# A change to a kernel

A Trainium2 kernel in raw Bass. Each change is traced through the code before it is run; then its result is given, and at the end why.

## The inputs

From the reference program:

~~~python
kernel_name = 'mk_conv_preact_d4_conv_nhwc16_r4_50ad56'
~~~

The reference program's inputs, by name, type and shape:

~~~text
x: float32 [4, 128, 128, 16]
L0_conv_h0: float32 [16, 16, 1, 1]
L0_conv_numerators: float32 [4, 16, 16, 8, 8]
L0_conv_denumerator: float32 [16, 16, 8, 8]
L1_conv_Wq: float32 [8, 8, 16, 4096]
L1_conv_bq: float32 [4096]
L1_conv_Wk: float32 [8, 8, 16, 4096]
L1_conv_bk: float32 [4096]
L1_conv_Wv: float32 [8, 8, 16, 4096]
L1_conv_bv: float32 [4096]
L1_conv_ln_scale: float32 [16]
L1_conv_ln_bias: float32 [16]
L1_conv_Wout: float32 [8, 8, 64, 1024]
L1_conv_bout: float32 [1024]
L2_conv_filters: float32 [3, 3, 16, 16]
L2_conv_bias: float32 [16]
L3_conv_h0: float32 [16, 16, 1, 1]
L3_conv_numerators: float32 [4, 16, 16, 8, 8]
L3_conv_denumerator: float32 [16, 16, 8, 8]
~~~

## The kernel

This version passes the check below. Parts that the changes do not touch are left out, as marked.

~~~python
from contextlib import ExitStack
import numpy as np
import concourse.bass as bass
from concourse import mybir
ALU = mybir.AluOpType
ACT = mybir.ActivationFunctionType
AX = mybir.AxisListType
F32 = mybir.dt.float32
def allocators(nc, ctx, prefix):
    sems = []
    def clear():
        nc.clear_and_free_semaphores(sems)
        nc.all_engine_barrier()
    ctx.callback(clear)
    def sb(name, shape, dt=F32):
        return ctx.enter_context(nc.sbuf_tensor(prefix + name, shape, dt))
    def ps(name, shape):
        return ctx.enter_context(nc.psum_tensor(prefix + name, shape, F32))
    def sem(name):
        sems.append(nc.alloc_semaphore(name=prefix + name))
        return sems[-1]
    return sb, ps, sem
L, FW, B, C = 128, 64, 4, 16
LAGS = 4
HALF = L // 2
ROW = 2 * (HALF + LAGS)
def dft_tables():
# ... lines 28 to 42 stand in the diff
    s = np.arange(FW, dtype=f64)
    fwd = np.zeros((2, L, 2, FW))
    fwd[0, :, 0], fwd[0, :, 1] = np.cos(tau * np.outer(n, s) / L), -np.sin(tau * np.outer(n, s) / L)
    fwd[0, :, 1, 0] = (-1.0) ** n
    odd = tau * np.outer(n, 2 * s + 1) / (2 * L)
    fwd[1, :, 0], fwd[1, :, 1] = np.cos(odd), -np.sin(odd)
    back = np.zeros((2, FW, L))
    back[0], back[1] = 2 * np.cos(tau * np.outer(s, n) / L) / L, -2 * np.sin(tau * np.outer(s, n) / L) / L
    back[0, 0], back[1, 0] = 1.0 / L, (-1.0) ** n / L
    back = back.reshape(L, L)
    respread = np.zeros((L, 2, FW, 2))
    for c in range(2):
        for k in range(FW):
            respread[c * FW + k, 0, k, c] = 1.0
    respread[:, 1] = (back @ fwd[1].reshape(L, 2 * FW)).reshape(L, 2, FW).transpose(0, 2, 1)
    respread = respread.reshape(L, L // 4, 4, 2).transpose(0, 1, 3, 2)
    inv = np.zeros((2, FW, 2, L))
    for par in range(2):
        a = tau * np.outer(2 * s + par, n) / (2 * L)
        inv[0, :, par], inv[1, :, par] = np.cos(a) / L, -np.sin(a) / L
# ... lines 63 to 69 stand in the diff
def patch_tables():
    f64 = np.float64
    u, v = np.repeat(np.arange(8), 8), np.tile(np.arange(8), 8)
    real = [(a, b) for a in (0, 4) for b in (0, 4)]
    pairs = [(a, b) for a in range(8) for b in range(8) if (a, b) not in real and (a, b) < ((-a) % 8, (-b) % 8)]
    ang = lambda fs: 2 * np.pi * np.array([[(a * x + b * y) / 8 for a, b in fs] for x, y in zip(u, v)], dtype=f64)
    cx, rl = ang(pairs), ang(real)
    re, im = np.cos(cx), -np.sin(cx)
    q = np.concatenate([re, im, re, im, np.cos(rl), np.zeros((64, 4))], 1)
    k = np.concatenate([re, im, im, re, np.cos(rl), np.zeros((64, 4))], 1)
    co, si = 2 * np.cos(cx).T / 64, -2 * np.sin(cx).T / 64
    back = np.concatenate([co, -co, si, si, np.cos(rl).T / 64, np.zeros((4, 64))])
    two = np.zeros((2, 2, 128, 2, 128))
    for n, m in enumerate((q, k)):
        for d in range(2):
            two[n, 0, 64 * d:64 * d + 64, d] = m
    pix, grp = np.arange(128) % 64, np.arange(128) % 16 // 2
    return {
        "patch_q": two[0, 0].reshape(128, 256), "patch_k": two[1, 0].reshape(128, 256), "patch_back": back,
        "over_dims": (pix[:, None] == pix) / 16.0, "average_groups": (grp[:, None] == grp) / 256.0,
        "average": np.full((128, 128), 1 / 256), "ident": np.eye(128),
    }
R32 = mybir.dt.float32r
GROUPS = L // 4
def split_high(eng, out, src):
    return eng.activation(out, src, ACT.Copy)
def split_low(eng, out, src, high):
    return eng.tensor_tensor(out, src, high.bitcast(F32), ALU.subtract)
def split_product(pe, out, w, x, first, last):
    pe.matmul(out, w[0], x[0], start=first, stop=False)
    pe.matmul(out, w[0], x[1], start=False, stop=False)
# ... lines 101 to 136 stand in the diff
        prod_ready, num_ready, quot_ready = sem("prod_ready"), sem("num_ready"), sem("quot_ready")
        spec_ready, mid_ready, lags_high, lags_low = sem("spec_ready"), sem("mid_ready"), sem("lags_high"), sem("lags_low")
# ... lines 139 to 148 stand in the diff
                for ab_ in range(2):
# ... lines 150 to 166 stand in the diff
                        sp.wait_ge(far_out[k], q * KB + 9 + 8 * jp)
                at = slice(GROUPS // PIECES * piece, GROUPS // PIECES * (piece + 1))
                sp.dma_start(scratch["filters"][at, :, q, jp].rearrange("g p n -> p g n"),
# ... lines 170 to 177 stand in the diff
                        store(q - 1, 0, blk - 10)
            step(1)
            with sp.Fori(2, QUARTERS) as q:
                step(q)
            for q, jp in ((QUARTERS - 2, 1), (QUARTERS - 1, 0), (QUARTERS - 1, 1)):
                for piece in range(PIECES):
# ... lines 184 to 206 stand in the diff
            n = q * 16 + g
            if not (isinstance(q, int) and n < 2):
                nc.tensor.wait_ge(lags_low, n - 1)
            for m in range(4):
                pair = 4 * g + m
                re, im = spec[:, k, 0, pair, :], spec[:, k, 1, pair, :]
                lo, hi = mid[g % 2][0:FW, m], mid[g % 2][FW:128, m]
                nc.tensor.matmul(lo, re, inv_h[:, 0], start=True, stop=False)
                nc.tensor.matmul(hi, im, inv_h[:, 0], start=True, stop=False)
                nc.tensor.matmul(lo, im, inv_h[:, 2], start=False, stop=True)
                mm = nc.tensor.matmul(hi, re, inv_h[:, 1], start=False, stop=True)
            mm.then_inc(mid_ready, 1)
        def to_slots(q, u):
            kb = u % KB
            if kb == 0:
                nc.tensor.wait_ge(lags_low, q * 16 + u // 2 + 8)
            nc.tensor.wait_ge(far_out[u % 2], q * KB + u // 2 + 1)
            for j in range(2):
                high, low = (lags[:, m, j, 2 * (KB - 1 - kb):2 * (KB - kb)].rearrange("p k i l -> p (k i l)") for m in range(2))
                nc.tensor.matmul(far[u % 2][:, :, j], high, respread[:, 0], start=True, stop=False)
                nc.tensor.matmul(far[u % 2][:, GROUPS // 2:, j], high, respread[:, 1, 128:], start=False, stop=False)
                mm = nc.tensor.matmul(far[u % 2][:, :, j], low, respread[:, 0], start=False, stop=True)
            mm.then_inc(far_ready, 1)
        @block.tensor
        def _(pe):
            pe.wait_ge(raw_in, 16 * 9)
            for t in range(8):
                if t >= 2:
                    pe.wait_ge(turned_out, t - 1)
# ... lines 236 to 272 stand in the diff
                act.wait_ge(mid_ready, q * 16 + g + 1)
                split_high(nc.scalar, lag_tile(0, g), mid[g % 2][:].rearrange("p i (k l) -> p i k l", l=LAGS)).then_inc(lags_high, 1)
            def slots_out(q, u):
                jp, kb = u // KB, u % KB
                act.wait_ge(far_ready, q * 2 * KB + u + 1)
                if kb == 0 and not (isinstance(q, int) and q == 0):
                    act.wait_ge(stored[jp], 16 * PIECES * q)
                nc.scalar.activation(stage[:, jp, :, :, kb, :], far[u % 2][:].rearrange("p g j (c s) -> p g (j c) s", c=2),
# ... lines 281 to 300 stand in the diff
                for u in SLOT_UNITS[blk]:
                    slots_out(QUARTERS - 1, u)
        @block.vector
        def _(dve):
            for t in range(8):
                dve.wait_ge(turned, t + 1)
                layer, ab_, half = t // 4, t // 2 % 2, t % 2
                for jq in range(4):
                    op = nc.vector.tensor_copy(
                        taps_ab[0:64, 4 * layer + jq, ab_].rearrange("r (j i) -> r i j", i=C)[:, 8 * half:8 * half + 8, :],
                        mid[t % 2][0:64, 0, :].rearrange("r (i q j) -> r q i j", q=4, j=4)[:, jq])
                op.then_inc(turned_out, 1)
            dve.memset(taps_ab[64:65, :, 1, :], 0.0)
            dve.memset(taps_ab[64:65, :, 0, :], 1.0).then_inc(edges_set, 1)
            dve.wait_ge(h0_in, 32)
            dve.wait_ge(turned_out, 8)
            dve.wait_ge(edges_set, 1)
            for layer in range(2):
                at = slice(4 * layer, 4 * layer + 4)
                nc.vector.tensor_tensor(h0_taps[:, at].rearrange("p q (j i) -> p q j i", i=C),
                                        taps_ab[:, at, 0].rearrange("p q (j i) -> p q j i", i=C),
                                        h0s[:, layer].rearrange("p i (q j) -> p q j i", j=4), ALU.mult).then_inc(edges_set, 1)
            dve.wait_ge(edges_set, 3)
# ... lines 324 to 352 stand in the diff
            for g in range(16):
                lags_rest(QUARTERS - 1, g)
# ... lines 355 to 375 stand in the diff
                    pool.wait_ge(rec_ready, n + 1)
# ... lines 377 to 385 stand in the diff
                nc.gpsimd.tensor_tensor(spec[:, k, 1, :, 0], spec[:, k, 1, :, 0], nyq[:, 0], ALU.add).then_inc(spec_ready, 1)
            combine(0, 0)
            combine(1, 1)
            with pool.Fori(1, QUARTERS // 2) as p:
                combine(2 * p, 0)
                combine(2 * p + 1, 1)
def spectrum(nc, image, source, scratch, const, tag):
    with ExitStack() as ctx:
        sb, ps, sem = allocators(nc, ctx, tag)
        ident = sb("ident", [128, 128])
        average = sb("average", [128, 128])
        fwd_w = sb("fwd_w", [L, 2, 128])
        eps = sb("eps", [128, 1])
        stats = sb("stats", [128, 32, 6])
        dev = sb("dev", [128, 32, 2])
        spread = sb("spread", [128, 32, 2])
        mean = sb("mean", [128, 32])
        var = sb("var", [128, 32])
        std = sb("std", [128, 32])
        rstd = sb("rstd", [128, 32])
        cols = sb("cols", [L, C, B, L])
        rows = sb("rows", [128, 4, B, 2, HALF + LAGS])
        turn = [ps(f"turn{k}", [128, 4, L]) for k in range(4)]
        freq = [ps(f"freq{k}", [128, B, L]) for k in range(2)]
        tot = ps("tot", [128, 64])
        image_in = [sem(f"image_in{b}") for b in range(B)]
        consts_in, stats_ready, zeroed = sem("consts_in"), sem("stats_ready"), sem("zeroed")
        sum_ready, mean_ready, dev_ready, sq_ready = sem("sum_ready"), sem("mean_ready"), sem("dev_ready"), sem("sq_ready")
        spread_ready, var_ready, std_ready, rstd_ready = sem("spread_ready"), sem("var_ready"), sem("std_ready"), sem("rstd_ready")
        turn_ready, cols_ready, freq_ready, rows_ready = sem("turn_ready"), sem("cols_ready"), sem("freq_ready"), sem("rows_ready")
# ... lines 416 to 418 left out
        def _(sp):
# ... lines 420 to 422 left out
            sp.dma_start(ident[:], const["ident"]).then_inc(consts_in, 16)
            sp.dma_start(average[:], const["average"]).then_inc(consts_in, 16)
            sp.dma_start(fwd_w[:], const["fwd_w"]).then_inc(consts_in, 16)
            for u in range(2 * C):
                i, par = u // 2, u % 2
                sp.wait_ge(rows_ready, u + 1)
                for part in range(2):
                    sp.dma_start(scratch["spectrum"][part, i, par * FW:(par + 1) * FW],
                                 rows[part * FW:(part + 1) * FW, u % 4].rearrange("p b q t -> p (b q t)")).then_inc(stored[u % 4], 16)
            for k in range(4):
                sp.wait_ge(stored[k], 16 * 2 * (2 * C // 4))
        @block.vector
        def _(dve):
            dve.memset(eps[:], 1e-5)
            dve.memset(rows[:, :, :, :, 0:LAGS].rearrange("p k b q t -> p (k b q) t"), 0.0).then_inc(zeroed, 1)
# ... lines 438 to 445 left out
            nc.vector.tensor_reduce(mean[:], tot[:].rearrange("p (n s) -> p n s", s=2), AX.X, ALU.add).then_inc(mean_ready, 1)
            dve.wait_ge(mean_ready, 1)
            nc.vector.tensor_tensor(dev[:], sample[:, :, :, 1], mean[:].unsqueeze(2).broadcast_to([128, 32, 2]),
                                    ALU.subtract).then_inc(dev_ready, 1)
            dve.wait_ge(dev_ready, 1)
            nc.vector.tensor_tensor(dev[:], dev[:], dev[:], ALU.mult).then_inc(sq_ready, 1)
            dve.wait_ge(sq_ready, 1)
            nc.vector.scalar_tensor_tensor(out=spread[:], in0=sample[:, :, :, 2], scalar=1.0 / 128, in1=dev[:],
                                           op0=ALU.mult, op1=ALU.add).then_inc(spread_ready, 1)
            dve.wait_ge(sum_ready, 2)
            nc.vector.tensor_reduce(var[:], tot[:].rearrange("p (n s) -> p n s", s=2), AX.X, ALU.add).then_inc(var_ready, 1)
            dve.wait_ge(std_ready, 1)
            nc.vector.reciprocal(rstd[:], std[:]).then_inc(rstd_ready, 1)
            dve.wait_ge(rstd_ready, 1)
            for i in range(C):
                dve.wait_ge(turn_ready, i + 1)
                for b in range(B):
                    n = 8 * b + i // 2
                    op = nc.vector.tensor_scalar(cols[:, i, b], turn[i % 4][:, b], mean[:, n:n + 1], rstd[:, n:n + 1],
                                                 ALU.subtract, ALU.mult)
                op.then_inc(cols_ready, 1)
        @block.scalar
        def _(act):
# ... lines 469 to 471 left out
            for u in range(2 * C):
# ... lines 473 to 475 left out
                nc.scalar.activation(rows[:, u % 4, :, :, LAGS:], freq[u % 2][:].rearrange("p b (t q) -> p b q t", q=2), ACT.Copy).then_inc(rows_ready, 1)
        @block.tensor
        def _(pe):
            def turn_channel(i):
                if i >= 4:
                    pe.wait_ge(cols_ready, i - 3)
                for b in range(B):
                    mm = nc.tensor.transpose(turn[i % 4][:, b], image[:, b, :, i], ident[:])
                mm.then_inc(turn_ready, 1)
            pe.wait_ge(consts_in, 48)
# ... lines 486 to 496 left out
            for i in range(C):
                pe.wait_ge(cols_ready, i + 1)
                for par in range(2):
                    u = 2 * i + par
                    if u >= 2:
                        pe.wait_ge(rows_ready, u - 1)
# ... lines 503 to 505 left out
def convolve(nc, layer, spare, scratch, tag):
# ... lines 507 to 511 left out
    EVEN, ODD, SUM = range(3)
    with ExitStack() as ctx:
        sb, ps, sem = allocators(nc, ctx, tag)
# ... lines 515 to 519 left out
        both = sb("both", [128, 2, B, HALF])
# ... lines 521 to 534 left out
        def load_rows(eng, g, k, s):
            at = scratch["spectrum"].rearrange("c i s n -> (c i) (s n)")[:, bass.ds(4 * B * ROW * g + B * ROW * s, B * ROW)]
            eng.dma_start(shifted[:, k, s].rearrange("p b q t -> p (b q t)")[:, 0:RUN],
                          bass.AP(tensor=at.tensor, offset=at.offset + 1, ap=[[L * B * ROW, 2 * C], [1, LAGS], [1, RUN]])).then_inc(rows_in[k], 16)
# ... lines 539 to 566 left out
        def _(pe):
            def product(k, phase):
                for kb in range(KB):
                    for s in range(4):
                        rows = total[:, k, B * s:B * s + B] if phase == SUM else shifted[:, k, s, :, phase]
                        mm = nc.tensor.matmul(
# ... lines 573 to 575 left out
                    if kb % 4 == 3:
                        mm.then_inc(progress, 1)
# ... lines 578 to 596 left out
        def _(pool):
            def sums(n, k):
                pool.wait_ge(filt_in[k], 64 * (n + 1))
                nc.gpsimd.tensor_tensor(filt[0:64, k, SUM], filt[0:64, k, EVEN], filt[0:64, k, ODD], ALU.add).then_inc(filt_summed, 1)
                pool.wait_ge(rows_in[k], 64 * (n + 1))
                rows = shifted[:, k].rearrange("p s b q t -> p (s b) q t")
                nc.gpsimd.tensor_tensor(total[:, k], rows[:, :, 0, 0:HALF], rows[:, :, 1, 0:HALF], ALU.add).then_inc(rows_summed, 1)
# ... lines 604 to 609 left out
        def _(dve):
            def drain(n, k):
                dve.wait_ge(odd_out, RING * n + k + 1)
                nc.vector.tensor_tensor(both[:, k % 2], acc_of(k, EVEN), odd[:, k % 2, :, 1:], ALU.add).then_inc(both_ready, 1)
                dve.wait_ge(stored[k], 16 * (n + 1))
                nc.vector.tensor_tensor(out[:, k, :, :, 0], acc_of(k, EVEN), odd[:, k % 2, :, 0:HALF], ALU.add)
            def finish(n, k):
                dve.wait_ge(progress, POINTS * (RING * n + k + 1))
                dve.wait_ge(both_ready, RING * n + k + 1)
                nc.vector.tensor_tensor(out[:, k, :, :, 1], acc_of(k, SUM), both[:, k % 2], ALU.subtract).then_inc(acc_out, 1)
# ... lines 620 to 638 left out
        def _(act):
            def lower_half(n, k):
                first = isinstance(n, int) and n == 0 and k == 0
                act.wait_ge(filt_in[k], 64 * (n + 1))
                for phases in (slice(EVEN, SUM), slice(SUM, 3)):
# ... lines 644 to 646 left out
                    nc.scalar.activation(filters_of(k, phases, 1, 1, first), filters_of(k, phases, 0, 0, first),
                                         ACT.Copy).then_inc(turned, 1)
            def move_odd(n, k):
                act.wait_ge(progress, POINTS * (RING * n + k) + HALVES_DONE)
                nc.scalar.activation(odd[:, k % 2, :, 1:], acc_of(k, ODD), ACT.Copy).then_inc(odd_out, 1)
# ... lines 652 to 671 left out
def back_to_image(nc, image, out_dram, scratch, const, tag):
    QUARTERS = 4
    UNITS = [(quarter, b) for quarter in range(QUARTERS) for b in range(B)]
    with ExitStack() as ctx:
        sb, ps, sem = allocators(nc, ctx, tag)
# ... lines 677 to 679 left out
        consts_in, done, added, out_stored = sem("consts_in"), sem("done"), sem("added"), sem("out_stored")
        prod_in = [sem(f"prod_in{k}") for k in range(QUARTERS)]
        block = ctx.enter_context(nc.Block())
        @block.sync
        def _(sp):
            sp.dma_start(inv_w[:], const["inv_w"]).then_inc(consts_in, 16)
            for quarter in range(QUARTERS):
                for par in range(2):
                    for c in range(2):
                        sp.dma_start(prod[FW * c:FW * (c + 1), quarter, par].rearrange("p j b h -> p j (b h)"),
                                     scratch["products"][FW * par:FW * (par + 1), 4 * quarter:4 * quarter + 4, c]).then_inc(prod_in[quarter], 16)
        @block.tensor
        def _(pe):
            pe.wait_ge(consts_in, 16)
            for u, (quarter, b) in enumerate(UNITS):
# ... lines 695 to 698 left out
                for j in range(4):
                    for par in range(2):
                        mm = nc.tensor.matmul(img[u % 4][:, j], prod[:, quarter, par, j, b], inv_w[:, par],
                                              start=par == 0, stop=par == 1)
                mm.then_inc(done, 1)
        @block.vector
        def _(dve):
            for u, (quarter, b) in enumerate(UNITS):
                dve.wait_ge(done, u + 1)
                at = image[:, b, :, 4 * quarter:4 * quarter + 4]
                nc.vector.tensor_tensor(at, at, img[u % 4][:].rearrange("p j w -> p w j"), ALU.add).then_inc(added, 1)
        @block.scalar
        def _(act):
            if out_dram is not None:
                for b in range(B):
                    act.wait_ge(added, 4 * (QUARTERS - 1) + b + 1)
# ... lines 715 to 717 left out
N = 512
# ... lines 719 to 723 left out
def to_patches(nc, io, image, mean, rstd, raw, scratch, const, tag):
    with ExitStack() as ctx:
        sb, ps, sem = allocators(nc, ctx, tag)
        ident = sb("ident", [128, 128])
        xt = sb("xt", [128, 8, PATCHES])
        average, eps, stats, dev, spread, var, std, tot = moments_tensors(sb, ps)
        turn = [ps(f"turn{k}", [128, 4, L]) for k in range(4)]
        ident_in, average_in, turned, moved, stored = (sem(n) for n in ("ident_in", "average_in", "turned", "moved", "stored"))
        next_in = sem("next_in")
        stats_ready, step, sum_ready, std_ready = sem("stats_ready"), sem("step"), sem("sum_ready"), sem("std_ready")
# ... lines 734 to 736 left out
        def _(sp):
            sp.dma_start(ident[:], const["ident"]).then_inc(ident_in, 16)
            sp.dma_start(average[:], const["average_groups"]).then_inc(average_in, 16)
            sp.dma_start(raw[:, 0], slabs(io["Wq"])[0]).then_inc(next_in, 16)
# ... lines 741 to 746 left out
        def _(pe):
            pe.wait_ge(ident_in, 16)
            for t in range(16):
                if t >= 4:
                    pe.wait_ge(moved, t - 3)
                for k in range(4):
                    b, ww = (4 * t + k) // 16, (4 * t + k) % 16
                    mm = nc.tensor.transpose(turn[t % 4][:, k], image[:, b, 8 * ww:8 * ww + 8, :].rearrange("h s c -> h (s c)"),
                                             ident[:])
                mm.then_inc(turned, 1)
# ... lines 757 to 762 left out
        def _(act):
            for t in range(16):
                act.wait_ge(turned, t + 1)
                nc.scalar.activation(xt[:, :, 64 * t:64 * t + 64], turn[t % 4][:].rearrange("p k (h r) -> p r (k h)", r=8),
                                     ACT.Copy).then_inc(moved, 1)
# ... lines 768 to 791 left out
def patch_correlate(nc, io, half, x, mean, rstd, raw, store, sums, scratch, const, tag):
    with ExitStack() as ctx:
        sb, ps, sem = allocators(nc, ctx, tag)
        raw = [raw[:, n] for n in range(2)]
# ... lines 796 to 807 left out
        consts_in, bias_in, x_in, scaled, x_high, x_low = (sem(n) for n in (
            "consts_in", "bias_in", "x_in", "scaled", "x_high", "x_low"))
        raw_in, high, low, done, out = ([sem(f"{n}_{m}") for m in "qk"] for n in ("raw_in", "high", "low", "done", "out"))
# ... lines 811 to 839 left out
        def _(pe):
            def project(n, t, k):
# ... lines 842 to 845 left out
                for r in range(8):
                    mm = split_product(pe, acc[n][k][:], [w[n][:, m, r, k] for m in range(2)], [x[:, m, r] for m in range(2)],
                                       r == 0, r == 7)
                mm.then_inc(done[n], 1)
            def transform(n, t, k):
                pe.wait_ge(src_low, 4 * t + 2 * n + k + 1)
                pe.wait_ge(pf_ready if n else qf_out, 2 * t + k)
                for p, (a, b) in enumerate(((0, 0), (0, 1), (1, 0))):
                    for d in range(2):
                        dim = slice(64 * d, 64 * d + 64)
                        mm = pe.matmul(freq[n][d][:], to_freq[n][dim, a, d], src[n][dim, k, b], start=p == 0, stop=p == 2)
                mm.then_inc(kf_done if n else qf_done, 1)
            def back(t, k):
                pe.wait_ge(pf_ready, 2 * t + k + 1)
                pe.wait_ge(o_out, 2 * t + k)
                for d in range(2):
                    mm = pe.matmul(o_ps[64 * d:64 * d + 64], gather[:], pf[:, k, d], start=True, stop=True)
                mm.then_inc(o_done, 1)
            def step(t, first):
                project(0, t, 0)
                project(0, t, 1)
                transform(0, t, 0)
                if not first:
                    transform(1, t - 1, 1)
                project(1, t, 0)
                if not first:
                    back(t - 1, 0)
                project(1, t, 1)
                transform(0, t, 1)
                transform(1, t, 0)
                if not first:
                    back(t - 1, 1)
# ... lines 878 to 889 left out
        def _(act):
# ... lines 891 to 896 left out
            def evacuate(n, t, k):
# ... lines 898 to 903 left out
                at = 2 * (t % 2) + k
# ... lines 905 to 937 left out
        def _(dve):
# ... lines 939 to 947 left out
            def pixels_out(t, k, d, g):
                dve.wait_ge(o_done, 2 * t + k + 1)
                flat = store[:].rearrange("p h d n -> p (h d n)")
                at = dve.snap(d * N + (2 * g + k) * 8 * N)
                nc.vector.tensor_copy(flat[:, bass.ds(at, N)], o_ps[:]).then_inc(o_out, 1)
            def step(t, d, g, first, last):
                if not first:
                    product(t - 1, 1)
                    pixels_out(t - 1, 0, d - 1 if g == 0 else d, 1 - g)
                if not last:
                    split(0, t + 1, 1 - g)
                product(t, 0)
                if not first:
                    pixels_out(t - 1, 1, d - 1 if g == 0 else d, 1 - g)
                if not last:
                    split(1, t + 1, 1 - g)
# ... lines 964 to 966 left out
            for b in range(2):
                at = slice(256 * b, 256 * b + 256)
# ... lines 969 to 975 left out
            for b in range(2):
                at = slice(256 * b, 256 * b + 256)
# ... lines 978 to 991 left out
        def _(pool):
# ... lines 993 to 996 left out
            def add(t, d, head):
# ... lines 998 to 1000 left out
                at = pool.snap(d * N + head * 8 * N)
                nc.gpsimd.tensor_tensor(sums[:, head], sums[:, head], flat[:, bass.ds(at, N)], ALU.add).then_inc(summed, 1)
            def step(t, d, g, first):
                rest(t, 0, 0)
                rest(t, 0, 1)
                if not first:
                    add(t - 1, d if g else d - 1, 2 * (1 - g))
                rest(t, 1, 0)
                rest(t, 1, 1)
                if not first:
                    add(t - 1, d if g else d - 1, 2 * (1 - g) + 1)
# ... lines 1012 to 1022 left out
def patch_norm(nc, io, store, sums, rstd, raw, const, tag):
    with ExitStack() as ctx:
        sb, ps, sem = allocators(nc, ctx, tag)
# ... lines 1026 to 1043 left out
        def _(pe):
# ... lines 1045 to 1047 left out
            for t, (h, d) in enumerate(TILES):
                pe.wait_ge(squared, t + 1)
                for e in range(2):
                    mm = pe.matmul(var_ps[h][:], over_dims[:], square[:, t % 2, e], start=d + e == 0, stop=d + e == 7)
# ... lines 1052 to 1079 left out
def patch_values(nc, io, x, store, rstd, raw, const, tag):
    with ExitStack() as ctx:
        sb, ps, sem = allocators(nc, ctx, tag)
# ... lines 1083 to 1090 left out
        raw_in, high, low = [sem(f"raw_in{k}") for k in range(2)], sem("high"), sem("low")
# ... lines 1092 to 1096 left out
        def _(sp):
            for e in range(2):
                at = slice(64 * e, 64 * e + 64)
# ... lines 1100 to 1111 left out
        def _(pe):
            with pe.Fori(0, 8) as d:
                for g in range(2):
                    pe.wait_ge(low, 2 * d + g + 1)
                    for k in range(2):
                        pe.wait_ge(used, 4 * d + 2 * g + k + 1)
                        for r in range(8):
                            mm = split_product(pe, v_ps[2 * g + k][:], [w[:, g, m, r, k] for m in range(2)],
# ... lines 1120 to 1168 left out
def patch_project(nc, io, half, store, next_raw, scratch, const, tag):
    with ExitStack() as ctx:
        sb, ps, sem = allocators(nc, ctx, tag)
        raw = sb("raw", [128, 2, 8 * 128])
# ... lines 1173 to 1179 left out
        raw_in = [sem(f"raw_in{k}") for k in range(2)]
# ... lines 1181 to 1237 left out
        def _(pe):
            def tile(t, k, first, last):
                pe.wait_ge(low, t + 1)
                for r in range(8):
                    mm = split_product(pe, acc[r][:], [w[:, k, m, r].rearrange("p s c -> p (s c)") for m in range(2)],
                                       [u[:, k, m] for m in range(2)], first, last)
                    if last:
                        mm.then_inc(acc_done, 1)
                if not last:
                    mm.then_inc(done, 1)
# ... lines 1248 to 1254 left out
def local_conv(nc, io, image, scratch, const, tag):
    with ExitStack() as ctx:
        sb, ps, sem = allocators(nc, ctx, tag)
# ... lines 1258 to 1261 left out
        ident = sb("ident", [128, 128])
# ... lines 1263 to 1265 left out
        edge = sb("edge", [96, B, 16, L])
        res = sb("res", [128, 3, 4, L])
        acc = [ps(f"acc{k}", [128, 4, L]) for k in range(3)]
        turn = [ps(f"turn{k}", [128, 4, 128]) for k in range(3)]
# ... lines 1270 to 1273 left out
        average_in, stats_ready, step, sum_ready = sem("average_in"), sem("stats_ready"), sem("step"), sem("sum_ready")
# ... lines 1275 to 1386 left out
def build(nc, io, const, out):
    scratch = {
        "filters": nc.dram_tensor("filters_dram", (GROUPS, 128, 8, 2, 256), F32, kind="Internal").ap(),
        "spectrum": nc.dram_tensor("spectrum_dram", (2, C, L, B * ROW), F32, kind="Internal").ap(),
        "products": nc.dram_tensor("products_dram", (L, C, 2, B * L), F32, kind="Internal").ap(),
        "patches": nc.dram_tensor("patches_dram", (2, 128, 8, N), F32, kind="Internal").ap(),
    }
    build_filters(nc, io, scratch, const)
    with nc.sbuf_tensor("mean1", [128, B], F32) as mean, nc.sbuf_tensor("rstd1", [128, B], F32) as rstd:
        with nc.sbuf_tensor("raw_weights", [128, 2, 8, 512], F32) as raw:
            with nc.sbuf_tensor("image0", [128, B, L, C], F32) as image:
# ... lines 1398 to 1403 left out
    with nc.sbuf_tensor("image1", [128, B, L, C], F32) as image:
        local_conv(nc, io, image, scratch, const, "l_")
        spectrum(nc, image, None, scratch, const, "s3_")
        with nc.sbuf_tensor("spare", [128, 2, 8, 512], F32) as spare:
            convolve(nc, 1, spare, scratch, "c3_")
        back_to_image(nc, image, out, scratch, const, "b3_")
def patch_mixer(nc, io, half, mean, rstd, raw, scratch, const):
    with nc.sbuf_tensor(f"xn{half}", [128, 2, 8, N], R32) as x, nc.sbuf_tensor(f"store{half}", [128, 4, 8, N], F32) as store:
        with nc.sbuf_tensor(f"sums{half}", [128, 4, N], F32) as sums:
            patch_correlate(nc, io, half, x, mean, rstd, raw, store, sums, scratch, const, f"q{half}_")
            with nc.sbuf_tensor(f"rstds{half}", [128, 4, N], F32) as rstds:
# ... lines 1415 to 1430 left out
    arrays, io, const = {}, {}, {}
# ... lines 1432 to 1437 left out
    for name, table in {**dft_tables(), **patch_tables()}.items():
        a = _np.ascontiguousarray(table.astype(_np.float32))
        arrays[f"const_{name}"] = a
        const[name] = nc.dram_tensor(f"const_{name}", a.shape, _mybir.dt.float32, kind="ExternalInput").ap()
# ... lines 1442 to 1445 left out
~~~

## The check

Each version is built for the chip and then run in the instruction-level simulator with its race detector on. The run must end, and the outputs must be finite and agree with the reference within bounds. A version can fail by a data race, a semaphore race, a deadlock, NaN or inf, wrong values, a read of memory that it has not written, or a refusal by the build. The simulator fills memory that was never written with NaN and refuses most reads of bytes that still belong to an earlier tile.

## Change 1, to the kernel above

~~~diff
--- before.py
+++ after.py
@@ -28,15 +28,21 @@
     f64 = np.float64
     n = np.arange(L, dtype=f64)
     tau = 2 * np.pi
-    p = np.repeat(np.arange(1, 9), 8).astype(f64)
-    q = np.tile(np.arange(1, 9), 8).astype(f64)
-    edge = [(a, b) for a in range(9) for b in range(9) if a == 0 or b == 0]
-    taps = np.zeros((65, FW + 1, 2, L))
+    p, q = np.repeat(np.arange(1, 9), 8), np.tile(np.arange(1, 9), 8)
+    taps_q = np.zeros((65, 17, L // 32, 32))
     for fw in range(FW + 1):
-        ang = tau * (np.outer(p, n) + (q * fw)[:, None]) / L
-        taps[:64, fw, 0], taps[:64, fw, 1] = np.cos(ang), -np.sin(ang)
-        e = sum(np.exp(-1j * tau * (n * a + fw * b) / L) for a, b in edge)
-        taps[64, fw, 0], taps[64, fw, 1] = e.real, e.imag
+        blk, r = (2 * (fw // 8) + fw % 2, fw % 8 // 2) if fw < FW else (16, 0)
+        for k in range(64):
+            turn = np.exp(-1j * tau * q[k] * fw / L)
+            taps_q[k, blk, r, 2 * p[k]:2 * p[k] + 2] = turn.real, turn.imag
+        first_row = np.exp(-1j * tau * np.arange(9) * fw / L).sum()
+        taps_q[64, blk, r, 0:2] = first_row.real, first_row.imag
+        taps_q[64, blk, r, 2:18:2] = 1.0
+    taps_p = np.zeros((L // 32, 32, 2, L))
+    for a in range(9):
+        c, d = np.cos(tau * n * a / L), np.sin(tau * n * a / L)
+        taps_p[:, 2 * a, 0], taps_p[:, 2 * a, 1] = c, -d
+        taps_p[:, 2 * a + 1, 0], taps_p[:, 2 * a + 1, 1] = d, c
     ang = tau * np.outer(n, n) / L
     lag_order = [8 * (15 - k) + 2 * (3 - l) + phase for k in range(16) for phase in range(2) for l in range(4)]
     inv_h = np.stack([np.cos(ang), np.sin(ang), -np.sin(ang)], 1)[:, :, lag_order] / L
@@ -63,7 +69,7 @@
     inv[0, 0, 0] = 0.5 / L
     inv[1, 0, 0] = 0.5 * (-1.0) ** n / L
     return {
-        "taps": taps.reshape(65, -1), "inv_h": inv_h.reshape(L, -1),
+        "taps_q": taps_q.reshape(65, -1), "taps_p": taps_p.reshape(L, -1), "inv_h": inv_h.reshape(L, -1),
         "fwd_w": fwd.reshape(2, L, L).transpose(1, 0, 2).reshape(L, -1),
         "respread": respread.reshape(L, -1), "inv_w": inv.reshape(L, -1),
     }
@@ -101,36 +107,37 @@
     return pe.matmul(out, w[1], x[0], start=False, stop=last)
 def build_filters(nc, io, scratch, const):
     QUARTERS, PAIRS = 8, 64
-    BLOCKS = [list(range(4 * n, 4 * n + 4)) for n in range(15)] + [[60, 61], [62, 63], [FW]]
-    NB = len(BLOCKS)
+    NB, OCTETS, CHUNKS = 18, 9, 6
+    CHUNK_AT = {5: 0, 6: 1, 12: 2, 13: 3, 14: 4, 17: 5}
     KB, PIECES = L // 8, 8
     with ExitStack() as ctx:
         sb, ps, sem = allocators(nc, ctx, "f_")
-        raw = sb("raw", [128, 8, 64])
-        ident = sb("ident", [128, 128])
         taps_ab = sb("taps_ab", [65, QUARTERS, 2, PAIRS])
-        table = sb("table", [65, 2, 4, 2, L])
+        taps_q = sb("taps_q", [65, 17, 128])
+        taps_p = sb("taps_p", [128, 2, L])
+        rows = sb("rows", [128, 17, 2, PAIRS])
         inv_h = sb("inv_h", [L, 3, L])
-        respread_raw = sb("respread_raw", [L, 2 * 128])
         respread = sb("respread", [L, 2, 2 * 128], R32)
-        h0s = sb("h0s", [65, 2, C, C])
-        h0_taps = sb("h0_taps", [65, QUARTERS, PAIRS])
         den = sb("den", [128, 2, 4, 2, PAIRS])
         sq = sb("sq", [128, 2, 4, 2, PAIRS])
         mag = sb("mag", [128, 2, 4, PAIRS])
         rec = sb("rec", [128, 2, 4, PAIRS])
         straight = sb("straight", [128, 2, 4, 2, PAIRS])
         crossed = sb("crossed", [128, 2, 4, 2, PAIRS])
-        ratio = sb("ratio", [128, 2, 4, 2, PAIRS])
         nyq = sb("nyq", [128, 2, PAIRS])
         spec = sb("spec", [L, 2, 2, PAIRS, FW])
         lags = sb("lags", [128, 2, 2, L // LAGS, C, LAGS], R32)
         stage = sb("stage", [128, 2, GROUPS, 4, KB, 4])
-        ab = [ps(f"ab{k}", [128, 4, 2, 2, PAIRS]) for k in range(2)]
+        early = stage[:].rearrange("p j g m k s -> p (j g m k s)")
+        raw = early[:, 0:512].rearrange("p (t n) -> p t n", t=8)
+        ident, respread_raw = early[:, 512:640], early[:, 640:896]
+        h0s = early[0:65, 896:1408].rearrange("p (y i j) -> p y i j", y=2, i=C)
+        h0_taps = early[0:65, 1408:1920].rearrange("p (q n) -> p q n", q=QUARTERS)
+        ab = ps("ab", [128, 8, 2, 2, PAIRS])
         mid = [ps(f"mid{k}", [128, 4, 128]) for k in range(2)]
         far = [ps(f"far{k}", [128, GROUPS, 2, 8]) for k in range(2)]
         raw_in, consts_in, h0_in = sem("raw_in"), sem("consts_in"), sem("h0_in")
-        table_in = [sem(f"table_in{k}") for k in range(2)]
+        taps_in, chunk_ready, rows_ready = sem("taps_in"), sem("chunk_ready"), sem("rows_ready")
         turned, turned_out, edges_set, taps_ready = sem("turned"), sem("turned_out"), sem("edges_set"), sem("taps_ready")
         respread_split = sem("respread_split")
         ab_ready, den_ready, mag_ready, rec_ready = sem("ab_ready"), sem("den_ready"), sem("mag_ready"), sem("rec_ready")
@@ -139,10 +146,14 @@
         far_ready, far_out = sem("far_ready"), [sem(f"far_out{k}") for k in range(2)]
         stored = [sem(f"stored{k}") for k in range(2)]
         block = ctx.enter_context(nc.Block())
-        def table_load(eng, blk):
-            fws = BLOCKS[blk]
-            eng.dma_start(table[:, blk % 2, 0:len(fws)],
-                          const["taps"][:, fws[0] * 2 * L:(fws[-1] + 1) * 2 * L]).then_inc(table_in[blk % 2], 16)
+        def width(blk):
+            return 4 if blk < 16 else 1
+        def kept(blk):
+            return slice(0, PAIRS if blk < 16 else PAIRS // 2)
+        def of_ab(blk, part, which):
+            h = blk % 2
+            columns = slice(0, PAIRS) if blk < 16 else slice(PAIRS // 2 * h, PAIRS // 2 * (h + 1))
+            return ab[:, 4 * h:4 * h + width(blk), part, which, columns]
         @block.sync
         def _(sp):
             for layer in range(2):
@@ -150,17 +161,14 @@
                     src = io[("den", "num")[ab_] + str(layer)].rearrange("(t a) b p q -> t (a b) (p q)", t=2)
                     for t in range(2):
                         sp.dma_start(raw[:, layer * 4 + ab_ * 2 + t, :], src[t]).then_inc(raw_in, 16)
-            sp.dma_start(ident[:], const["ident"]).then_inc(raw_in, 16)
+            sp.dma_start(ident, const["ident"]).then_inc(raw_in, 16)
             sp.dma_start(inv_h[:], const["inv_h"]).then_inc(consts_in, 16)
             sp.dma_start(respread_raw[:], const["respread"]).then_inc(consts_in, 16)
             for layer in range(2):
                 h0 = io[f"h0{layer}"].rearrange("i j a b -> (a b) (i j)")
                 sp.dma_start(h0s[:, layer], h0.broadcast_to([65, 256])).then_inc(h0_in, 16)
-            table_load(sp, 0)
-            table_load(sp, 1)
-            for blk in range(2, NB):
-                sp.wait_ge(ab_ready, blk - 1)
-                table_load(sp, blk)
+            sp.dma_start(taps_q[:], const["taps_q"].rearrange("k (b m) -> k b m", b=17)).then_inc(taps_in, 16)
+            sp.dma_start(taps_p[:], const["taps_p"].rearrange("k (o n) -> k o n", o=2)).then_inc(taps_in, 16)
             def store(q, jp, piece):
                 if piece == 0:
                     for k in range(2):
@@ -170,8 +178,8 @@
                              stage[:, jp, at].rearrange("p g m k s -> p g (m k s)")).then_inc(stored[jp], 16)
             def step(q):
                 for blk in range(NB):
-                    sp.wait_ge(ab_ready, q * NB + blk - 1)
-                    table_load(sp, blk)
+                    if blk not in (0, 1, 10):
+                        sp.wait_ge(ab_ready, q * OCTETS + blk // 2)
                     if 2 <= blk < 10 and not (isinstance(q, int) and q == 1):
                         store(q - 2, 1, blk - 2)
                     if blk >= 10:
@@ -184,23 +192,36 @@
                     store(q, jp, piece)
             for jp in range(2):
                 sp.wait_ge(stored[jp], 16 * PIECES * QUARTERS)
-        def transform_taps(q, blk):
-            n = q * NB + blk
-            nc.tensor.wait_ge(table_in[blk % 2], 16 * (q * (NB // 2) + blk // 2 + 1))
+        def first_axis(q, c):
+            n = q * CHUNKS + c
             if not (isinstance(q, int) and n < 2):
-                nc.tensor.wait_ge(prod_ready, n - 1)
-            for k in range(len(BLOCKS[blk])):
-                for part in range(2):
-                    mm = nc.tensor.matmul(ab[blk % 2][:, k, part], table[:, blk % 2, k, part],
-                                          taps_ab[:, q], start=True, stop=True)
+                nc.tensor.wait_ge(rows_ready, n - 1)
+            blocks = range(3 * c, min(3 * c + 3, 17))
+            for b in blocks:
+                mm = nc.tensor.matmul(mid[c % 2][:, b - 3 * c], taps_q[:, b], taps_ab[:, q], start=True, stop=True)
+            mm.then_inc(chunk_ready, 1)
+        def second_axis(q, octet):
+            nc.tensor.wait_ge(rows_ready, q * CHUNKS + (2 * octet + 1) // 3 + 1)
+            if not (isinstance(q, int) and q == 0 and octet == 0):
+                nc.tensor.wait_ge(prod_ready, q * NB + 2 * octet)
+            for part in range(2):
+                if octet < 8:
+                    for r in range(4):
+                        mm = nc.tensor.matmul(ab[:, 2 * r:2 * r + 2, part], taps_p[32 * r:32 * r + 32, part],
+                                              rows[32 * r:32 * r + 32, 2 * octet:2 * octet + 2], start=True, stop=True)
+                else:
+                    for h in range(2):
+                        at = slice(PAIRS // 2 * h, PAIRS // 2 * (h + 1))
+                        mm = nc.tensor.matmul(ab[:, 4 * h, part, :, at], taps_p[0:32, part], rows[0:32, 16, :, at],
+                                              start=True, stop=True)
             mm.then_inc(ab_ready, 1)
         LAG_GROUPS, SLOT_UNITS = [range(0)] * NB, [range(0)] * NB
         for n in range(4):
             LAG_GROUPS[1 + n], LAG_GROUPS[8 + n] = range(2 * n, 2 * n + 2), range(8 + 2 * n, 10 + 2 * n)
         for n, at in enumerate((0, 5, 10)):
             SLOT_UNITS[5 + n] = range(at, (5, 10, 16)[n])
-        for n in range(5):
-            SLOT_UNITS[12 + n] = range(16 + 3 * n, 19 + 3 * n if n < 4 else 32)
+        for n, at in enumerate((16, 18, 20, 23, 26, 29)):
+            SLOT_UNITS[12 + n] = range(at, (18, 20, 23, 26, 29, 32)[n])
         def lag_tile(half, g):
             return lags[:, half, g // 4 % 2, :, 4 * (g % 4):4 * (g % 4) + 4, :].rearrange("p k i l -> p i k l")
         def to_lags(q, k, g):
@@ -236,37 +257,58 @@
                 nc.tensor.transpose(mid[t % 2][0:64, 0, :], raw[:, t, :], ident[:]).then_inc(turned, 1)
             pe.wait_ge(turned_out, 8)
             pe.wait_ge(taps_ready, 2)
-            def turn_back(q, k, blk):
+            pe.wait_ge(taps_in, 32)
+            def turn_back(q, k, blk, chunks):
                 if blk == 1:
                     pe.wait_ge(spec_ready, q + 1)
+                if blk == 8 and chunks:
+                    pe.wait_ge(rows_ready, CHUNKS * (q + 2) + 2)
                 for g in LAG_GROUPS[blk]:
                     to_lags(q, k, g)
                 for u in SLOT_UNITS[blk]:
                     to_slots(q, u)
-            def step(q, k):
+                if blk in CHUNK_AT and chunks:
+                    pe.wait_ge(lags_low, q * 16 + (8 if blk < 8 else 16))
+                    first_axis(q + 2, CHUNK_AT[blk])
+            def step(q, k, chunks):
                 for blk in range(NB):
-                    transform_taps(q + 1, blk)
-                    turn_back(q, k, blk)
+                    if blk % 2 == 0:
+                        second_axis(q + 1, blk // 2)
+                    if blk == 0:
+                        pe.wait_ge(rows_ready, CHUNKS * (q + 2))
+                    turn_back(q, k, blk, chunks)
+            for c in range(CHUNKS):
+                first_axis(0, c)
             for blk in range(NB):
-                transform_taps(0, blk)
+                if blk % 2 == 0:
+                    second_axis(0, blk // 2)
+                if blk in CHUNK_AT:
+                    first_axis(1, CHUNK_AT[blk])
             pe.wait_ge(consts_in, 32)
             pe.wait_ge(respread_split, 2)
-            step(0, 0)
-            with pe.Fori(1, QUARTERS // 2) as p:
-                step(2 * p - 1, 1)
-                step(2 * p, 0)
+            step(0, 0, True)
+            with pe.Fori(1, QUARTERS // 2 - 1) as p:
+                step(2 * p - 1, 1, True)
+                step(2 * p, 0, True)
+            step(QUARTERS - 3, 1, True)
+            step(QUARTERS - 2, 0, False)
             for blk in range(NB):
-                turn_back(QUARTERS - 1, 1, blk)
+                turn_back(QUARTERS - 1, 1, blk, False)
         @block.scalar
         def _(act):
             def split_den(q, blk):
-                n, f, s = q * NB + blk, len(BLOCKS[blk]), blk % 2
-                act.wait_ge(ab_ready, n + 1)
+                n, f, s, at = q * NB + blk, width(blk), blk % 2, kept(blk)
+                act.wait_ge(ab_ready, q * OCTETS + blk // 2 + 1)
                 if not (isinstance(q, int) and n < 2):
                     act.wait_ge(prod_ready, n - 1)
                     act.wait_ge(mag_ready, n - 1)
-                nc.scalar.activation(den[:, s, 0:f], ab[s][:, 0:f, :, 0], ACT.Copy)
-                nc.scalar.activation(sq[:, s, 0:f], ab[s][:, 0:f, :, 0], ACT.Square).then_inc(den_ready, 1)
+                nc.scalar.activation(den[:, s, 0:f, :, at], of_ab(blk, slice(0, 2), 0), ACT.Copy)
+                nc.scalar.activation(sq[:, s, 0:f, :, at], of_ab(blk, slice(0, 2), 0), ACT.Square).then_inc(den_ready, 1)
+            def rows_out(q, c):
+                n = min(3, 17 - 3 * c)
+                act.wait_ge(chunk_ready, q * CHUNKS + c + 1)
+                nc.scalar.activation(rows[:, 3 * c:3 * c + n].rearrange("p b a n -> p b (a n)"), mid[c % 2][:, 0:n],
+                                     ACT.Copy).then_inc(rows_ready, 1)
             def lags_out(q, g):
                 if g % 8 == 0 and not (isinstance(q, int) and q == 0 and g == 0):
                     act.wait_ge(far_ready, q * 2 * KB + 2 * g)
@@ -281,20 +323,32 @@
                                      ACT.Copy).then_inc(far_out[u % 2], 1)
             for k in range(2):
                 act.sem_inc(far_out[k], 1)
-            def step(q):
+            def step(q, chunks):
                 for blk in range(NB):
-                    split_den(q + 1, blk)
+                    if blk % 2 == 0:
+                        split_den(q + 1, blk)
+                        split_den(q + 1, blk + 1)
                     for g in LAG_GROUPS[blk]:
                         lags_out(q, g)
                     for u in SLOT_UNITS[blk]:
                         slots_out(q, u)
-            act.wait_ge(consts_in, 32)
-            split_high(nc.scalar, respread[:, 0], respread_raw[:]).then_inc(respread_split, 1)
+                    if blk in CHUNK_AT and chunks:
+                        rows_out(q + 2, CHUNK_AT[blk])
+            for c in range(CHUNKS):
+                rows_out(0, c)
             for blk in range(NB):
-                split_den(0, blk)
-            step(0)
-            with act.Fori(1, QUARTERS - 1) as q:
-                step(q)
+                if blk == 1:
+                    act.wait_ge(consts_in, 32)
+                    split_high(nc.scalar, respread[:, 0], respread_raw[:]).then_inc(respread_split, 1)
+                if blk % 2 == 0:
+                    split_den(0, blk)
+                    split_den(0, blk + 1)
+                if blk in CHUNK_AT:
+                    rows_out(1, CHUNK_AT[blk])
+            step(0, True)
+            with act.Fori(1, QUARTERS - 2) as q:
+                step(q, True)
+            step(QUARTERS - 2, False)
             for blk in range(NB):
                 for g in LAG_GROUPS[blk]:
                     lags_out(QUARTERS - 1, g)
@@ -324,29 +378,38 @@
             for layer in range(2):
                 at = slice(4 * layer, 4 * layer + 4)
                 nc.vector.tensor_tensor(taps_ab[:, at, 1], taps_ab[:, at, 1], h0_taps[:, at], ALU.add).then_inc(taps_ready, 1)
-            dve.wait_ge(respread_split, 1)
-            split_low(nc.vector, respread[:, 1], respread_raw[:], respread[:, 0]).then_inc(respread_split, 1)
-            def quotient(q, blk):
-                n, f, s = q * NB + blk, len(BLOCKS[blk]), blk % 2
+            def products(q, blk):
+                n, f, s, at = q * NB + blk, width(blk), blk % 2, kept(blk)
                 dve.wait_ge(den_ready, n + 1)
                 if not (isinstance(q, int) and n < 2):
                     dve.wait_ge(quot_ready, n - 1)
-                nc.vector.tensor_tensor(straight[:, s, 0:f], ab[s][:, 0:f, :, 1], den[:, s, 0:f], ALU.mult)
-                nc.vector.tensor_tensor(crossed[:, s, 0:f, 0], ab[s][:, 0:f, 1, 1], den[:, s, 0:f, 0], ALU.mult)
-                nc.vector.tensor_tensor(crossed[:, s, 0:f, 1], ab[s][:, 0:f, 0, 1], den[:, s, 0:f, 1],
+                nc.vector.tensor_tensor(straight[:, s, 0:f, :, at], of_ab(blk, slice(0, 2), 1), den[:, s, 0:f, :, at], ALU.mult)
+                nc.vector.tensor_tensor(crossed[:, s, 0:f, 0, at], of_ab(blk, 1, 1), den[:, s, 0:f, 0, at], ALU.mult)
+                nc.vector.tensor_tensor(crossed[:, s, 0:f, 1, at], of_ab(blk, 0, 1), den[:, s, 0:f, 1, at],
                                         ALU.mult).then_inc(prod_ready, 1)
+            def reciprocal(q, blk):
+                n, f, s, at = q * NB + blk, width(blk), blk % 2, kept(blk)
                 dve.wait_ge(mag_ready, n + 1)
-                nc.vector.reciprocal(rec[:, s, 0:f], mag[:, s, 0:f]).then_inc(rec_ready, 1)
+                nc.vector.reciprocal(rec[:, s, 0:f, at], mag[:, s, 0:f, at]).then_inc(rec_ready, 1)
             def lags_rest(q, g):
                 dve.wait_ge(lags_high, q * 16 + g + 1)
                 split_low(nc.vector, lag_tile(1, g), mid[g % 2][:].rearrange("p i (k l) -> p i k l", l=LAGS), lag_tile(0, g)).then_inc(lags_low, 1)
             def step(q):
-                for blk in range(NB):
-                    quotient(q + 1, blk)
-                    for g in LAG_GROUPS[blk]:
-                        lags_rest(q, g)
-            for blk in range(NB):
-                quotient(0, blk)
+                for blk in range(0, NB, 2):
+                    products(q + 1, blk)
+                    products(q + 1, blk + 1)
+                    for b in range(blk, blk + 2):
+                        for g in LAG_GROUPS[b]:
+                            lags_rest(q, g)
+                        reciprocal(q + 1, b)
+            for blk in range(0, NB, 2):
+                products(0, blk)
+                products(0, blk + 1)
+                reciprocal(0, blk)
+                reciprocal(0, blk + 1)
+                if blk == 2:
+                    dve.wait_ge(respread_split, 1)
+                    split_low(nc.vector, respread[:, 1], respread_raw[:], respread[:, 0]).then_inc(respread_split, 1)
             step(0)
             with dve.Fori(1, QUARTERS - 1) as q:
                 step(q)
@@ -355,21 +418,21 @@
         @block.gpsimd
         def _(pool):
             def magnitude(q, blk):
-                n, f, s = q * NB + blk, len(BLOCKS[blk]), blk % 2
+                n, f, s, at = q * NB + blk, width(blk), blk % 2, kept(blk)
                 pool.wait_ge(den_ready, n + 1)
                 if not (isinstance(q, int) and n < 2):
                     pool.wait_ge(rec_ready, n - 1)
-                nc.gpsimd.tensor_tensor(mag[:, s, 0:f], sq[:, s, 0:f, 0], sq[:, s, 0:f, 1], ALU.add).then_inc(mag_ready, 1)
+                nc.gpsimd.tensor_tensor(mag[:, s, 0:f, at], sq[:, s, 0:f, 0, at], sq[:, s, 0:f, 1, at], ALU.add).then_inc(mag_ready, 1)
             def combine(q, k):
                 magnitude(q, 0)
                 for blk in range(NB):
-                    n, f, s = q * NB + blk, len(BLOCKS[blk]), blk % 2
+                    n, f, s, at = q * NB + blk, width(blk), blk % 2, kept(blk)
                     pool.wait_ge(prod_ready, n + 1)
                     if not (isinstance(q, int) and n < 2):
                         pool.wait_ge(quot_ready, n - 1)
-                    nc.gpsimd.tensor_tensor(ratio[:, s, 0:f, 0], straight[:, s, 0:f, 0], straight[:, s, 0:f, 1], ALU.add)
-                    nc.gpsimd.tensor_tensor(ratio[:, s, 0:f, 1], crossed[:, s, 0:f, 0], crossed[:, s, 0:f, 1],
-                                            ALU.subtract).then_inc(num_ready, 1)
+                    for term, op in ((straight, ALU.add), (crossed, ALU.subtract)):
+                        last = nc.gpsimd.tensor_tensor(term[:, s, 0:f, 0, at], term[:, s, 0:f, 0, at], term[:, s, 0:f, 1, at], op)
+                    last.then_inc(num_ready, 1)
                     if blk + 1 < NB:
                         magnitude(q, blk + 1)
                     pool.wait_ge(num_ready, n + 1)
@@ -377,9 +440,9 @@
                     if blk == 0 and not (isinstance(q, int) and q < 2):
                         pool.wait_ge(mid_ready, 16 * (q - 1))
                     for part in range(2):
-                        out = nyq[:, part:part + 1] if blk == NB - 1 else \
-                            spec[:, k, part, :, BLOCKS[blk][0]:BLOCKS[blk][-1] + 1].rearrange("p n f -> p f n")
-                        op = nc.gpsimd.tensor_tensor(out, ratio[:, s, 0:f, part], rec[:, s, 0:f], ALU.mult)
+                        out = spec[:, k, part, :, 4 * blk:4 * blk + 4].rearrange("p n f -> p f n") if blk < 16 else \
+                            nyq[:, part:part + 1, PAIRS // 2 * s:PAIRS // 2 * (s + 1)]
+                        op = nc.gpsimd.tensor_tensor(out, (straight, crossed)[part][:, s, 0:f, 0, at], rec[:, s, 0:f, at], ALU.mult)
                     op.then_inc(quot_ready, 1)
                 pool.wait_ge(quot_ready, (q + 1) * NB)
                 nc.gpsimd.tensor_tensor(spec[:, k, 0, :, 0], spec[:, k, 0, :, 0], nyq[:, 1], ALU.subtract)
~~~

### Trace

1. Hunks in order.
   - `dft_tables`: `taps` gives way to `taps_q` (65×17×4×32) and `taps_p` (4×32×2×128); the return dict follows.
   - Allocation: `table` and `ratio` go; `taps_q`, `taps_p` and `rows` come. `raw`, `ident`, `respread_raw`, `h0s` and `h0_taps` become views `early` of `stage`. `ab` is one four-bank tensor. `taps_in`, `chunk_ready` and `rows_ready` replace `table_in`.
   - Sync: table loads go; stores are paced by `ab_ready` per octet.
   - PE: `first_axis` (into `mid`), `second_axis` (into `ab`), new `SLOT_UNITS`, `CHUNK_AT`.
   - ACT: `rows_out`, paired `split_den`, moved `split_high`.
   - DVE: `quotient` is split into `products` and `reciprocal`; `split_low` moves.
   - Pool: numerators in place; two half blocks at the Nyquist row.

2. Tables. Block `2*(fw//8)+fw%2`, row tile `r = fw%8//2`, columns `2p, 2p+1` hold the real and imaginary parts of exp(-i·q·fw). `taps_p` part 0 gives c·re + d·im and part 1 gives -d·re + c·im, which is exp(-ia·n) times the row. The edge row holds the sum over b=0..8 at a=0, and ones at m=2,4,..,16 for a=1..8 with b=0, the old `edge` set. The largest column is 17, below 32; unused columns are zero, so every row of `rows` is finite.

3. Frequency mapping. `ab[:, 2*r:2*r+2, part]` from `rows[32*r:32*r+32, 2*octet:2*octet+2]` puts frequency 8·octet+2r+h at index 2r+h. `of_ab` for blk=2·octet+h reads 4h..4h+3, which is frequency 4·blk onward and matches `spec[..., 4*blk:4*blk+4]`. At octet 8, blk 16 takes columns 0:32 at index 0 and blk 17 takes 32:64 at index 4; `nyq[..., 32*s:...]` receives both halves.

4. PSUM space and row tiles. `ab` is 8·256·4 = 8 KiB, four banks; `mid` and `far` take two each, eight in all. Could different row tiles write one bank together? Index 2r..2r+1 is 2 KiB, so each r has its own bank. Octet 8 writes banks 0 and 2 from row tile 0 only, with the `prod_ready` wait before it and before the next octet. Start partitions 0/32/64/96 are tile positions the Trainium skill's TensorE page lists, so r=3 is legal there.

5. Can `second_axis` overwrite `ab` under a reader? It waits `prod_ready >= q*NB + 2*octet`, all earlier products, and each product waited on `den_ready`, after ACT's two reads. While DVE reads blk in banks 0–1, ACT reads blk+1 in banks 2–3, so ACT and DVE do not meet. One increment on the last matmul suffices, since matmuls complete in program order.

6. `rows` is single-buffered: can `rows_out(q+2,c)` overwrite blocks still to be read for q+1? Chunk 0 (blocks 0–2) is at blk 5, after octets 0, 1, 2. Chunk 1 (3–5) is at 6, after octet 2. Chunk 2 (6–8) is at 12, after octet 4. Chunk 3 (9–11) is at 13, after octet 5. Chunk 4 (12–14) is at 14, after octet 7 of the same trip. Chunk 5 (15–16) is at 17, after octet 8. `chunk_ready` therefore follows those reads on PE. The read side waits `(2*octet+1)//3 + 1`: octet 0 → 1, octet 4 → 4, octet 8 → 6, the chunk of its later block.

7. `mid` is shared with the lag groups. Chunks at 5, 6 wait `lags_low >= 16q+8`; those at 12 onward wait 16q+16, so both readers are done. Lags at blk 8 wait `rows_ready >= 6(q+2)+2`, chunks 0 and 1 out. Lags in the next step wait all six at blk 0. Within chunks, n≥2 waits `rows_ready >= n-1`, the same-parity predecessor. The transposes before are closed by `turned_out, 8`.

8. Totals. Chunks: q=0 and 1 before the steps, then q+2 = 2..7 from steps 0..5, giving 48. Step 6 (`chunks` False) waits `CHUNKS*8` = 48 and is met. The PE loop p=1,2 covers steps 1–4, then 5 and 6; ACT's `Fori(1, 6)` covers 1–5, then 6. `ab_ready` ends at 72; sync waits at most 63+8 = 71.

9. Views on `stage`: can `slots_out` write it before `raw`, `ident`, `h0s` or `respread_raw` were read? `slots_out` waits `far_ready`. PE raises that only after its transposes, `taps_ready, 2` and `respread_split, 2`, the last raised by DVE's `split_low`. `taps_ready` comes after the DVE reads of `h0s` and `h0_taps`. That chain orders every early access. The views end at float 1920 of 16384.

10. DVE/Pool chain. `products(n)` waits `quot_ready >= n-1`, guarding `straight`, `crossed` and, since `reciprocal(n)` follows it on DVE, `rec` as well. `den` is guarded by `prod_ready n-1`, `sq` by `mag_ready n-1`, `mag` by `rec_ready n-1`. The in-place numerator reads and writes identical addresses; Pool waits `num_ready` before multiplying.

11. Deadlock by pairing? Initially products 0 and 1 need den 1, 2 only. Reciprocal 0 needs mag 0; mag 1 needs product 0. Product 2 needs quot 0, product 3 needs quot 1, hence reciprocal 1, already issued. In a middle trip at blk 4, `split_den(5)` needs mag 3, which needs reciprocal 1. `products(5)` needs quot 3 and reciprocal 3, which sits behind lags g 2–5; PE and ACT reach those at blk 2–3 without needing products 4. PE's octet 2 needs products 3 only. No cycle appears.

12. Stores. `slots_out(q,u=16)` waits for store (q-1,1), done in sync step q+1 at blk 2–9, needing at most `ab_ready` 9(q+1)+4, an octet that PE issues at blk 6 of step q, before blk 12. Store (q-1,0) needs at most 9q+8, complete before step q. Skipping blk 10 drops only pacing; `far_out` still orders the data. `split_low` in the blk 2 trip follows ACT's blk 1 `split_high`.

13. SBUF: removed 2+0.5+8+1+2+2+4 = 19.5 KiB; added 8.5+1+8.5 = 18 KiB, a net fall. `SLOT_UNITS` covers 16..31 once, up to index 17. DMA and `taps_in` 32 match two loads.

14. Weighing. No fault was found. The riskiest new access is the single-buffered `rows` overwrite, closed by `act.wait_ge(chunk_ready, q * CHUNKS + c + 1)` behind in-order matmuls. Residual doubt lies in how the builder takes operands at partition 96. The forecast is a pass.

Verdict before the run: it passes the check (chance of passing: 85 in 100).

### Result

The version passed the check. It also gave the right result on a Trainium2 chip.

## Why change 1 passed

A near version failed with a data race:

~~~text
PsumBankConflict: PSUM bank conflict (core 0): PE WRITE(f_mid1) and the earlier Activation READ(f_mid1) both use PSUM bank 5, partitions 0-31, and nothing orders them: the earlier instruction is Activation instruction #589 and engine PE is only synchronized with Activation instructions through #586.
Prior Instruction I-4841 : ACT Activation wait:S[f_chunk_ready]>=R[Activation_tmp_4838] out=[dt.float32@f_rows_set+1920:[[2176, 128], [1, 256]]] in=[dt.float32@f_mid1_set:[[512, 128], [1, 256]], 0, 1, 0] func=ActivationFunctionType.Copy  update:S[f_rows_ready]++1
[cut]
~~~

From that version to this one:

~~~diff
--- before.py
+++ after.py
@@ -179,5 +179,6 @@
             def step(q):
                 for blk in range(NB):
-                    sp.wait_ge(ab_ready, q * OCTETS + blk // 2)
+                    if blk not in (0, 1, 10):
+                        sp.wait_ge(ab_ready, q * OCTETS + blk // 2)
                     if 2 <= blk < 10 and not (isinstance(q, int) and q == 1):
                         store(q - 2, 1, blk - 2)
@@ -261,6 +262,4 @@
                 if blk == 1:
                     pe.wait_ge(spec_ready, q + 1)
-                    if chunks:
-                        pe.wait_ge(rows_ready, CHUNKS * (q + 2))
                 if blk == 8 and chunks:
                     pe.wait_ge(rows_ready, CHUNKS * (q + 2) + 2)
@@ -276,4 +275,6 @@
                     if blk % 2 == 0:
                         second_axis(q + 1, blk // 2)
+                    if blk == 0:
+                        pe.wait_ge(rows_ready, CHUNKS * (q + 2))
                     turn_back(q, k, blk, chunks)
             for c in range(CHUNKS):
~~~

The weak place is `mid`, which now carries the lag transforms and the first-axis chunks. Chunk 5 uses `mid[1]`, and the last one made is `first_axis(7, 5)`, issued by `step(QUARTERS - 3, 1, True)`. The next step, `step(QUARTERS - 2, 0, False)`, makes no chunks but still writes `mid` in `to_lags` at blk 1. There `lags_low, n - 1` covers the reads of earlier lag groups (DVE's, and through them ACT's), not the read of chunk 5, and octet 0's wait asks for just 43 of `rows_ready`. What closes it is `pe.wait_ge(rows_ready, CHUNKS * (q + 2))` at blk 0, with no condition: it waits for 48 there.

The near version had that wait at blk 1 under `if chunks:`, so this one step lost it. Its message fits: the ACT read of `f_mid1` writes `f_rows` at element 1920, and 1920/128 is block 15, with 256 elements for two blocks. That is chunk 5, waiting on `f_chunk_ready` with a register value, as in ACT's loop. Nothing ordered PE's write after it. The message does not print the trip; the step is likely `QUARTERS - 2`, since every step with chunks kept the wait.

That two engines may not be in one bank and quadrant at once comes from the message and the Trainium skill's PSUM page.

The trace in hindsight. The forecast was right. 

Step 7 decided it with "Lags in the next step wait all six at blk 0", and step 8 took the critical case: step 6 with `chunks` False waits 48, and 8 quarters of 6 chunks give 48. Step 14 ranked the `rows` overwrite as riskiest, whereas the near version broke at `mid`, which step 7 had closed.

The pass settles the doubt over operands at partition 96 for the build and simulator; the reported chip run gave the right result as well. Step 12 rests on `slots_out` and `store`, whose lines are printed in the kernel: `stored` holds back the overwrite of `stage`, and `far_out` orders the data.

To carry over. When a PSUM buffer gains a second producer whose work stops before the loop ends, check that the wait for its last evacuation also stands in the first step that no longer runs that producer.
